# A change to a kernel

A Trainium2 kernel in raw Bass. Each change is traced through the code before it is run; then its result is given, and at the end why.

## The inputs

The reference program's inputs, by name, type and shape:

~~~text
x: float32 [3125, 160]
src: int32 [100000]
dst: int32 [100000]
edge_attr_16: float32 [100000, 16]
edge_attr_3: float32 [100000, 3]
edge_attr_4: float32 [100000, 4]
edge_attr_64: float32 [100000, 64]
node_vec1: float32 [3125, 1]
L0_gnn_Wfc1: float32 [16, 64]
L0_gnn_Wfc2: float32 [64, 192]
L0_gnn_Wsc0: float32 [64, 64]
L0_gnn_Wsc1: float32 [32, 32]
L0_gnn_Wl1_0: float32 [64, 64]
L0_gnn_Wl1_1: float32 [32, 32]
L0_gnn_Wl2_s: float32 [96, 64]
L0_gnn_Wl2_v: float32 [96, 32]
L0_gnn_Wa: float32 [96, 1]
L1_gnn_W_skip0: float32 [64, 96]
L1_gnn_W_skip1: float32 [32, 32]
L1_gnn_W_nl0: float32 [64, 64]
L1_gnn_W_nl1: float32 [32, 32]
L1_gnn_W_fc1: float32 [64, 64]
L1_gnn_W_fc2: float32 [64, 224]
L1_gnn_W_out_s: float32 [96, 96]
L1_gnn_W_out_v: float32 [128, 32]
~~~

## The kernel

This version passes the check below. Parts that the changes do not touch are left out, as marked.

~~~python
from contextlib import ExitStack
import concourse.bass as bass
from concourse import mybir
F32 = mybir.dt.float32
I32 = mybir.dt.int32
ALU = mybir.AluOpType
ACT = mybir.ActivationFunctionType
AX = mybir.AxisListType
N = 3125
E = 100000
S, V = 64, 32
F = S + 3 * V
BN = 125
NB = N // BN
GB = 5
NG = NB // GB
EP = 125
EC = E // EP
TILE = 128
T = 4
STEP = T * TILE
# ... lines 22 to 33 stand in the diff
SIDE = 192
# ... lines 35 to 41 stand in the diff
KEY = (21, 69)
KEEP = (F, SIDE)
OPS = (9, 10)
FIN = (13, 9)
ROOT = (11, 7)
N_W = 31
def gnn_kernel(nc, x, src, dst, edge_attr_16, edge_attr_3, edge_attr_4, edge_attr_64, node_vec1,
               Wfc1, Wfc2, Wsc0, Wsc1, Wl1_0, Wl1_1, Wl2_s, Wl2_v, Wa,
               W_skip0, W_skip1, W_nl0, W_nl1, W_fc1, W_fc2, W_out_s, W_out_v, out):
    with ExitStack() as ctx:
        def sb(name, shape, dt=F32):
            return ctx.enter_context(nc.sbuf_tensor(name, shape, dt))
        def sem(name):
            return ctx.enter_context(nc.semaphore(name))
# ... lines 56 to 61 stand in the diff
        part = sb("part", [128, 1])
        ident = sb("ident", [128, 128])
        ones = sb("ones", [128, 128])
        x_sb = sb("x_sb", [BN, NB * F])
        xp = sb("xp", [BN, NB * F])
        side = sb("side", [BN, NB * SIDE])
        acc = sb("acc", [BN, NB * MW])
        attr = sb("attr", [BN, NB])
# ... lines 70 to 81 left out
        node_s = [sb("node_s0", [S, 2 * S]), sb("node_s1", [S, S + 96])]
        node_v = [sb("node_v0", [96, 192]), sb("node_v1", [96, 192])]
        fc1 = [sb("fc1_0", [S, 2, 128]), sb("fc1_1", [128, 128])]
        fc2 = [sb("fc2_0", [128, 192]), sb("fc2_1", [128, 224])]
# ... lines 86 to 91 stand in the diff
        cum = sb("cum", [NB, 2])
        wgt = sb("wgt", [NB, 2])
        big = sb("big", [NB, 1])
        pre = sb("pre", [EP, 2, NB])
        blk125 = sb("blk125", [128, 2, NSTEP])
        start_f = sb("start_f", [1, NSTEP])
        start_i = [sb("start_i0", [1, NSTEP], I32), sb("start_i1", [1, NSTEP], I32)]
        accoff_i = [sb("accoff_i0", [1, NSTEP], I32), sb("accoff_i1", [1, NSTEP], I32)]
# ... lines 100 to 126 left out
        def carve(whole, at_, *shape):
            n = 1
            for s in shape:
                n *= s
            flat = whole[0:EP, at_:at_ + n]
            return flat if len(shape) == 1 else flat.rearrange(
                "p (a b) -> p a b" if len(shape) == 2 else "p (a b c) -> p a b c",
                **dict(zip("abc", shape)))
        dst_i = acc[:, 0:EC].bitcast(I32)
        src_i = acc[:, EC:2 * EC].bitcast(I32)
        key_i = [dst_i, src_i]
        next_i = acc[:, 2 * EC:3 * EC].bitcast(I32)
        blk = [acc[:, 3 * EC:4 * EC], acc[:, 4 * EC:5 * EC]]
        gflat = gsh[:, :, :, :].rearrange("p b t w -> p (b t w)")
        oh = carve(gflat, 0, EC)
        run = carve(gflat, EC, EC)
# ... lines 143 to 163 stand in the diff
        s_e3 = sem("s_e3")
        s_w = sem("s_w")
        s_iota = sem("s_iota")
        s_const = sem("s_const")
        s_zero = sem("s_zero")
# ... lines 169 to 175 stand in the diff
        s_cum = sem("s_cum")
        s_reach = sem("s_reach")
        s_tab = sem("s_tab")
        s_tabs = sem("s_tabs")
        s_flag = sem("s_flag")
        s_posd = sem("s_posd")
# ... lines 182 to 187 stand in the diff
        s_tail = sem("s_tail")
        s_tailw = sem("s_tailw")
        s_load = [sem("s_load0"), sem("s_load1")]
        s_made = sem("s_made")
        s_row0 = [sem("s_row00"), sem("s_row01")]
        s_meta = sem("s_meta")
        s_metaw = sem("s_metaw")
        s_load1 = [sem(f"s_load1{u}") for u in range(SL)]
        s_made1 = sem("s_made1")
        s_row1 = [sem(f"s_row1{u}") for u in range(SL)]
        scaled = sem("scaled")
        s_clear = sem("s_clear")
# ... lines 200 to 215 left out
        rows_in = [[sem(f"rows_in{k}{u}") for u in range(UN)] for k in range(2)]
        gathered = [[sem(f"gathered{k}{u}") for u in range(SL)] for k in range(2)]
# ... lines 218 to 227 left out
        def turns(eng, body, after, moves=None):
# ... lines 229 to 240 left out
        def before(s, n):
            return isinstance(s, int) and s < n
        def use(u, turn):
            return turn * (UN // SL) + u // SL
        def groups(eng, body):
            body(0)
            with eng.Fori(1, NG) as g:
                body(g)
        def group_of(t, g, width):
            return t[:, bass.ds(g * (GB * width), GB * width)].rearrange("p (b w) -> p b w", w=width)
        @block.sync
        def _(sp):
            last = EC - 1
            kd = dst.rearrange("(p c) -> p c", p=EP)
            ks = src.rearrange("(p c) -> p c", p=EP)
            sp.dma_start(dst_i, kd).then_inc(s_keys, 16)
            sp.dma_start(src_i, ks).then_inc(s_keys, 16)
            nxt = dst[1:1 + (EP - 1) * EC].rearrange("(p c) -> p c", p=EP - 1)
            sp.wait_ge(s_sort, 1)
            sp.dma_start(next_i[0:EP - 1, :], nxt).then_inc(s_keys, 16)
            sp.dma_start(next_i[EP - 1:EP, 0:last], dst[E - EC + 1:E].rearrange("(a c) -> a c", a=1)).then_inc(s_keys, 16)
            sp.dma_start(x_sb[:, :].rearrange("p (b f) -> p b f", f=F), x.rearrange("(b p) f -> p b f", p=BN)).then_inc(s_x, 16)
            with nc.allow_non_contiguous_dma(reason="one number of each node"):
                sp.dma_start(attr[:, :].unsqueeze(2), node_vec1.rearrange("(b p) f -> p b f", p=BN)).then_inc(s_x, 16)
            sp.dma_start(st[:, :, :].rearrange("p g w -> p (g w)"), edge_attr_3.rearrange("(p c) m -> p (c m)", p=EP)).then_inc(s_e3, 16)
            for k, w in enumerate((Wl1_1, Wsc1, W_nl1, W_skip1)):
                for m in range(3):
# ... lines 268 to 291 left out
            d4 = edge_attr_4.rearrange("(p c) f -> p (c f)", p=EP)
            d64 = edge_attr_64.rearrange("(p c) f -> p (c f)", p=EP)
            o0 = ordered[0][0:E, :].rearrange("(p c) w -> p (c w)", p=EP)
            def load(j, u):
                for t, d, w in ((in16, d16, 16), (in4, d4, 4)):
                    sp.dma_start(t[:, u, :, :].rearrange("p c w -> p (c w)"),
                                 d[:, bass.ds(j * (CH * w), CH * w)]).then_inc(s_load[u], 16)
            def store(j, u):
# ... lines 300 to 321 stand in the diff
            def put_table(k, staging):
                sp.wait_ge(s_ev[k], 2 * NB)
                sp.dma_start(table[k].rearrange("(b p) f -> p b f", p=BN),
                             staging[:, :].rearrange("p (b f) -> p b f", f=F)).then_inc(s_table[k], 16)
            def edge_rows(k):
                flat = ordered[k].rearrange("e w -> (e w)")
                n = STEP * ROWW[k]
                def body(s, u, turn):
                    if not before(s, UN):
                        sp.wait_ge(products[k], s * OPS[k] - (UN - 1) * OPS[k])
                    at_ = sp.value_load(start_i[k][0:1, bass.ds(s, 1)], min_val=0, max_val=E * ROWW[k])
                    sp.dma_start(rows[k][:, u, :], flat[bass.ds(at_, n)].rearrange("(p w) -> p w", p=128)).then_inc(rows_in[k][u], 16)
                def moves(s, u, turn):
                    v = u % SL
                    if not before(s, SL):
                        sp.wait_ge(s_row1[v], use(u, turn) * (16 * SC))
                    sp.dma_start(in64[:, v, :, :].rearrange("p c w -> p (c w)"),
# ... lines 339 to 351 stand in the diff
                sp.wait_ge(s_row1[v], 16 * SC * MOVES * (UN // SL))
            edge_rows(1)
            def put(g):
                sp.wait_ge(s_fin[1], (g + 1) * FIN[1])
                sp.dma_start(out.rearrange("(b p) f -> p b f", p=BN)[:, bass.ds(g * GB, GB), :], xn[:, :, :]).then_inc(s_put, 16)
            groups(sp, put)
            sp.wait_ge(s_put, 16 * NG)
        @block.gpsimd
        def _(pool):
            nc.gpsimd.iota(iota_i[:, :], [[1, NSTEP]], base=0, channel_multiplier=0).then_inc(s_iota, 1)
            nc.gpsimd.iota(part_i[:, :], [[1, 1]], base=0, channel_multiplier=1).then_inc(s_iota, 1)
            pool.wait_ge(s_flag, 1)
            unsorted = pool.value_load(flag_i[0:1, 0:1], min_val=0, max_val=E)
            pool.wait_ge(s_posd, 1)
            with pool.If(unsorted != 0):
                with pool.Fori(0, NCH // 2) as i:
                    for u in range(2):
                        pool.wait_ge(s_made, i * 2 + u + 1)
                        pool.sem_inc(passed[1], 1)
# ... lines 371 to 376 stand in the diff
                    pool.wait_ge(rows_in[k][u], (turn + 1) * 16)
                    if not before(s, SL):
                        pool.wait_ge(products[k], s * OPS[k] - (SL - 1) * OPS[k])
                    pool.sem_inc(passed[1], 1)
                    for t in range(T):
                        i_ap = rows[k][:, u, t * ROWW[k] + IDX[k]:t * ROWW[k] + IDX[k] + 1].bitcast(I32)
                        pool.indirect_dma_start(gath[:, u % SL, t * F:(t + 1) * F], None, table[k],
                                                bass.IndirectOffsetOnAxis(ap=i_ap, axis=0)).then_inc(gathered[k][u % SL], 16)
                def moves(s, u, turn):
                    pool.wait_ge(s_made1, s + 1)
                    pool.sem_inc(passed[1], 1)
# ... lines 388 to 394 stand in the diff
                    with pool.Fori(LOOPED, MOVES) as i:
                        for u in range(UN):
                            moves(i * UN + u, u, i)
            edge_gather(0)
# ... lines 399 to 404 left out
        def _(pe):
            def mm(o, l, r, start=True, stop=True):
                return nc.tensor.matmul(o, l, r, start=start, stop=stop)
            def node_prep_group(k, g):
                pe.wait_ge(s_xn[k], g + 1)
                first = isinstance(g, int) and g == 0
                for j in range(GB):
                    if not (first and j < 1):
                        pe.wait_ge(s_xc[k], g * GB + max(j - 1, 0))
                    pe.sem_inc(passed[3], 1)
                    nc.tensor.transpose(pz[0:S, j % 2, 0:BN], xn[:, j, 0:S], ident[0:BN, 0:BN])
                    nc.tensor.transpose(pz[0:96, j % 2, 128:128 + BN], xn[:, j, S:F],
                                        ident[0:BN, 0:BN]).then_inc(s_xt[k], 1)
                for j in range(GB):
                    pe.wait_ge(s_xc[k], g * GB + j + 1)
                    if not (first and j < 1):
                        pe.wait_ge(s_ev[k], g * (2 * GB) + 2 * max(j - 1, 0))
                    for n, (w, c, col) in enumerate(node_columns(k)):
                        rws = S if c == 0 else 96
                        last = mm(pa[0:BN, j % 2, col:col + w.shape[1]], xT[0:rws, j, c, :], w)
                    last.then_inc(s_mm[k], 1)
            def finish_group(k, g):
                first = isinstance(g, int) and g == 0
                vw = 96 if k == 0 else 128
                pe.wait_ge(s_st[k], g + 1)
                for j in range(GB + 1):
                    if j < GB:
# ... lines 432 to 434 left out
                        for m in range(3):
                            last = nc.tensor.transpose(pz[0:vw, j % 2, BN * (m + 1):BN * (m + 2)],
                                                       st[:, j, 96 + vw * m:96 + vw * (m + 1)], ident[0:BN, 0:BN])
                        last.then_inc(s_at[k], 1)
                    if j >= 1:
# ... lines 440 to 445 left out
                        for m in range(3):
                            last = mm(po[:, q, sw + V * m:sw + V * (m + 1)], sT[0:vw, q % 2, BN * (m + 1):BN * (m + 2)],
                                      out_v[k][0:vw, :])
                        last.then_inc(s_ao[k], 1)
            def edge_loop(k):
# ... lines 451 to 455 left out
                def body(s, u, turn):
                    if is_step(s):
# ... lines 458 to 461 left out
                        if k == 0:
                            last = nc.tensor.transpose(pz[0:T * ew, 0, 0:128], flat[:, u % 2, 0:T * ew], ident[:, :])
                        else:
                            for j in range(2):
                                last = nc.tensor.transpose(pz[:, 0, 128 * j:128 * (j + 1)], flat[:, u % 2, 128 * j:128 * (j + 1)], ident[:, :])
                        last.then_inc(transposed[k], 1)
                    s1, b1 = s - 1, (u + 1) % 2
                    if is_step(s1):
# ... lines 470 to 472 left out
                        if k == 0:
                            for j in range(2):
                                last = mm(pz[:, 1, 128 * j:128 * (j + 1)], w1[:, j, :], efT[0:S, b1, 0:128])
                        else:
                            last = mm(pz[:, 1, 0:256], w1[:, :], efT[:, b1, :])
                        last.then_inc(hidden[k], 1)
                    s2, b2 = s - 2, u % 2
                    if is_step(s2):
# ... lines 481 to 483 left out
                        for t in range(T):
                            h = S * (t // 2)
                            last = mm(pw[:, b2, t, 0:ww], hT[h:h + S, b2, t % 2, :], w2[h:h + S, :])
                        last.then_inc(weighted[k], 1)
                    s3, b3 = s - 3, (u + 1) % 2
                    if is_step(s3):
# ... lines 490 to 493 left out
                        for t in range(T):
                            last = mm(pa[0:BN, b3, 0:mw], hot[:, b3, t, :], msg[:, b3, t, 0:mw], start=(t == 0), stop=(t == T - 1))
                        last.then_inc(scattered[k], 1)
                turns(pe, body, 3)
            pe.wait_ge(s_const, 1)
            pe.wait_ge(s_cnt, 1)
            for k in range(2):
                mm(pa[0:NB, 0, k:k + 1], cnt[:, k, :], ones[0:EP, 0:1])
            mm(pa[0:1, 0, 8:9], viol[:, :], ones[0:EP, 0:1]).then_inc(s_tot, 1)
            pe.wait_ge(s_nst, 1)
            mm(pa[0:NB, 0, 16:18], upto[0:NB, 0:NB], nst[:, :]).then_inc(s_cum, 1)
            pe.wait_ge(s_reach, 1)
            for k in range(2):
                mm(pa[0:1, k, 32:32 + NSTEP], wgt[:, k:k + 1], reach[:, k, :])
                mm(pa[:, k, 256:256 + NSTEP], isblk, reach[:, k, :])
                mm(pz[0:EP, k, 0:NB], below[0:EP, 0:EP], cnt[:, k, :], stop=False)
                last = mm(pz[0:EP, k, 0:NB], totb[:, k, 0:EP], below[0:NB, 0:NB], start=False)
            last.then_inc(s_tab, 1)
# ... lines 512 to 519 stand in the diff
                finish_group(0, g)
                node_prep_group(1, g)
            groups(pe, between)
            pe.wait_ge(s_ev[1], 2 * NB)
            edge_loop(1)
            pe.wait_ge(added[1], NSTEP)
            groups(pe, lambda g: finish_group(1, g))
        @block.scalar
        def _(act):
            def node_prep_group(k, g):
                first = isinstance(g, int) and g == 0
                for j in range(GB):
                    act.wait_ge(s_xt[k], g * GB + j + 1)
                    if not first:
                        act.wait_ge(s_mm[k], g * GB + j + 1 - GB)
                    nc.scalar.copy(xT[0:S, j, 0, :], pz[0:S, j % 2, 0:BN])
                    nc.scalar.copy(xT[:, j, 1, :], pz[0:96, j % 2, 128:128 + BN]).then_inc(s_xc[k], 1)
                staging = xp if k == 0 else x_sb
                for j in range(GB):
                    act.wait_ge(s_mm[k], g * GB + j + 1)
                    b = g * GB + j
                    t_out = staging[:, bass.ds(b * F, F)]
                    s_out_ = side[:, bass.ds(b * SIDE, KEEP[k])]
                    if k == 0:
                        a = attr[:, bass.ds(b, 1)]
                        nc.scalar.activation(t_out, pa[0:BN, j % 2, 0:F], ACT.Copy, scale=a).then_inc(s_ev[k], 1)
                        nc.scalar.activation(s_out_, pa[0:BN, j % 2, F:F + KEEP[k]], ACT.Copy, scale=a).then_inc(s_ev[k], 1)
                    else:
                        nc.scalar.copy(t_out, pa[0:BN, j % 2, 0:F]).then_inc(s_ev[k], 1)
                        nc.scalar.copy(s_out_, pa[0:BN, j % 2, F:F + KEEP[k]]).then_inc(s_ev[k], 1)
            def finish_group(k, g):
                first = isinstance(g, int) and g == 0
# ... lines 552 to 561 left out
                    act.wait_ge(s_fin[1], g * FIN[1] + 2)
                    nc.scalar.activation(fs[:, :, 0:S], tm[:, :, 0:S], ACT.Silu)
                    nc.scalar.activation(fs[:, :, S:96], tm[:, :, S:96], ACT.Sigmoid).then_inc(s_act[1], 1)
                act.wait_ge(s_fin[k], g * FIN[k] + ROOT[k])
# ... lines 566 to 572 stand in the diff
                nc.scalar.copy(r[:, :, 0:64], in64[:, v, :, :])
                nc.scalar.copy(r[:, :, 64:68], inmeta[:, v, :, 0:4])
                nc.scalar.copy(r[:, :, 68:70].bitcast(I32), inmeta[:, v, :, 4:6].bitcast(I32)).then_inc(s_made1, 1)
            def edge_loop(k):
                def is_step(s):
                    return not isinstance(s, int) or 0 <= s < NSTEP
                ew = 16 if k == 0 else 64
                def body(s, u, turn):
                    if is_step(s):
                        act.wait_ge(rows_in[k][u], (turn + 1) * 16)
# ... lines 583 to 601 left out
                    if is_step(s2):
# ... lines 603 to 608 left out
                        else:
                            nc.scalar.activation(h, pz[:, 1, 0:256], ACT.Relu).then_inc(activated[k], 1)
                            u2, turn2 = (u - 2) % UN, s2 // UN if isinstance(s2, int) else turn - 1 if u < 2 else turn
                            act.wait_ge(gathered[1][u2 % SL], (use(u2, turn2) + 1) * (16 * T))
                            if not (isinstance(s2, int) and s2 < 2):
                                act.wait_ge(products[1], s2 * OPS[1] - OPS[1])
                            for t in range(T):
                                for m in range(3):
                                    h_m = rows[1][:, u2, t * ROWW[1] + SH[1] + m:t * ROWW[1] + SH[1] + m + 1]
                                    last = nc.scalar.activation(gsh[:, b2, t, m * F:(m + 1) * F], gath[:, u2 % SL, t * F:(t + 1) * F],
# ... lines 619 to 624 stand in the diff
            nc.scalar.mul(node_s[0][:, 0:S], raw_s[:, 0, :], inv8)
            nc.scalar.mul(node_s[0][:, S:2 * S], raw_s[:, 1, :], inv8)
            for m in range(3):
                is_m = comp[:, m:m + 1]
# ... lines 629 to 631 left out
                last = nc.scalar.activation(node_v[1][:, 96 + V * m:96 + V * m + V], raw_v[:, 3, :], ACT.Copy, scale=is_m)
                if m == 2:
                    last.then_inc(s_kron, 1)
# ... lines 635 to 640 left out
            nc.scalar.mul(out_v[1][96:128, :], out_v[1][96:128, :], 2 ** -0.5).then_inc(s_scaled, 1)
            act.wait_ge(s_x, 32)
            def prep(g):
                if not (isinstance(g, int) and g == 0):
# ... lines 645 to 654 stand in the diff
                    act.wait_ge(s_row0[u], turn * (16 * CH))
                c = bass.ds(j * CH, CH)
                r0 = row0[:, u, :, :]
                nc.scalar.copy(r0[:, :, 0:16], in16[:, u, :, :])
                nc.scalar.copy(r0[:, :, 16:20], in4[:, u, :, :])
                ri = r0.bitcast(I32)
# ... lines 661 to 671 stand in the diff
                for u in range(SL):
                    moves(g * UN + LOOPED * UN + u, u, g + LOOPED)
                node_prep_group(1, g)
                for u in range(SL, UN):
                    moves(g * UN + LOOPED * UN + u, u, g + LOOPED)
            groups(act, between)
            edge_loop(1)
            groups(act, lambda g: finish_group(1, g))
        @block.vector
        def _(dve):
            chain = [0]
            def link(ins):
                chain[0] += 1
                ins.then_inc(s_sort, 1)
                dve.wait_ge(s_sort, chain[0])
            tt, ts, stt, cp = nc.vector.tensor_tensor, nc.vector.tensor_scalar, nc.vector.scalar_tensor_tensor, nc.vector.tensor_copy
# ... lines 688 to 690 left out
            nc.vector.memset(ones_row, 1.0)
            nc.vector.memset(ones[:, :], 1.0)
            for k in range(2):
                link(nc.vector.memset(tail[k], 0.0))
            for k in range(2):
                last = nc.vector.memset(tail[k][:, KEY[k]:KEY[k] + 1].bitcast(I32), 2 * N)
            last.then_inc(s_tail, 1)
            link(nc.vector.memset(dst_at, 0))
# ... lines 699 to 704 stand in the diff
            link(stt(comp3[:, :], comp3[:, :], 3.0, iota[0:96, 0:3], ALU.mult, ALU.add))
            ts(comp[:, :], comp3[:, :], part[0:96, 0:1], None, ALU.is_equal)
            ts(ident[:, :], iota[:, 0:128], part[:, 0:1], None, ALU.is_equal)
            ts(below, iota[:, 0:128], part[:, 0:1], None, ALU.is_gt)
# ... lines 709 to 731 stand in the diff
            link(ts(nst[:, :], tot[:, :], 1.0 / STEP, (STEP - 1.0) / STEP - 0.5 + 0.5 / STEP, ALU.mult, ALU.add))
            ts(nst[:, :], nst[:, :], ROUND, ROUND, ALU.add, ALU.subtract).then_inc(s_nst, 1)
            dve.wait_ge(s_nst, 1)
            link(stt(wgt[:, :], nst[:, :], -float(STEP), tot[:, :], ALU.mult, ALU.add))
            link(ts(wgt[:, :], wgt[:, :], big[:, 0:1], None, ALU.add))
            dve.wait_ge(s_cum, 1)
            link(cp(cum[:, :], pa[0:NB, 0, 16:18]))
            for k in range(2):
                ts(totb[:, k, :], ones[0:NB, :], tot[:, k:k + 1], None, ALU.mult)
                last = ts(reach[:, k, :], iota[0:NB, :], cum[:, k:k + 1], None, ALU.is_ge)
            last.then_inc(s_reach, 1)
# ... lines 743 to 749 left out
            nc.vector.memset(oh, 0.0).then_inc(s_tabs, 1)
            dve.wait_ge(s_e3, 16)
            link(tt(sh_all, ea3, ea3, ALU.mult))
            nc.vector.tensor_reduce(tmp, sh_all, AX.X, ALU.add).then_inc(s_sq, 1)
            dve.wait_ge(s_len, 1)
            link(nc.vector.reciprocal(oh, run))
            link(ts(oh, oh, 3 ** 0.5, None, ALU.mult))
            cp(meta[:, :, 4:5].bitcast(I32), dst_i.unsqueeze(2))
# ... lines 758 to 788 stand in the diff
                    return not isinstance(s, int) or 0 <= s < NSTEP
                def add(s, b):
                    at_ = dve.value_load(accoff_i[k][0:1, bass.ds(s, 1)], min_val=0, max_val=(NB - 1) * MW)
                    dve.wait_ge(scattered[k], s + 1)
                    if not (isinstance(s, int) and s < 1):
                        dve.wait_ge(added[k], s)
                    mw = CNT + 1 if k == 0 else MW
                    a = acc[:, bass.ds(at_, mw)]
                    tt(a, a, pa[0:BN, b, 0:mw], ALU.add).then_inc(added[k], 1)
                def body(s, u, turn):
                    if is_step(s):
# ... lines 800 to 819 left out
                        dve.wait_ge(rows_in[k][u], (turn + 1) * 16)
# ... lines 821 to 823 left out
                        ts(kl[:, :], key, blk125[:, k, bass.ds(s, 1)], None, ALU.subtract).then_inc(P, 1)
# ... lines 825 to 827 left out
                        dve.wait_ge(gathered[k][u % SL], (use(u, turn) + 1) * (16 * T))
                        if k == 0:
                            tt(tu[:, :, :], Wt[:, :, 0:96], R[:, :, 16:17].to_broadcast([128, T, 96]), ALU.mult).then_inc(P, 1)
                            tt(tq[:, :, :], Wt[:, :, 96:160], Gs, ALU.mult).then_inc(P, 1)
                            tt(A4, Gv, shv, ALU.mult).then_inc(P, 1)
                            after(1)
                            tt(hot[:, b, :, :], iota[:, 0:BN].unsqueeze(1).to_broadcast([128, T, BN]),
                               kl[:, :].unsqueeze(2).to_broadcast([128, T, BN]), ALU.is_equal).then_inc(P, 1)
                            after(2)
                            tt(M[:, :, 0:S], tu[:, :, 0:S], Gs, ALU.mult).then_inc(P, 1)
                            tt(Mv[:, :, :, S:96], tu[:, :, S:96].unsqueeze(2).to_broadcast([128, T, 3, V]), Gv, ALU.mult).then_inc(P, 1)
                            after(3)
                            tt(Mv[:, :, :, 0:S], tqb, shs, ALU.mult).then_inc(P, 1)
                            after(4)
                            tt(M[:, :, S:F].rearrange("p t (m v) -> p t m v", m=3), A4, wv(160), ALU.mult).then_inc(P, 1)
                        else:
                            dve.wait_ge(scaled, s + 1)
                            X = gsh[:, b, :, :]
# ... lines 846 to 850 left out
                            nc.vector.tensor_reduce(td[:, :, :], d, AX.X, ALU.add).then_inc(P, 1)
                            after(1)
                            tt(hot[:, b, :, :], iota[:, 0:BN].unsqueeze(1).to_broadcast([128, T, BN]),
                               kl[:, :].unsqueeze(2).to_broadcast([128, T, BN]), ALU.is_equal).then_inc(P, 1)
                            tt(A4[:, :, 0:2, :], comps(224, 2), comps(96, 2), ALU.subtract).then_inc(P, 1)
                            tt(A4[:, :, 2:3, :], comps(128, 1), comps(384, 1), ALU.subtract).then_inc(P, 1)
                            tt(M[:, :, 0:S], Wt[:, :, 0:S], Gs, ALU.mult).then_inc(P, 1)
                            tt(Mv[:, :, :, 0:S], X.rearrange("p t (m f) -> p t m f", m=3)[:, :, :, 0:S],
                               Wt[:, :, S:2 * S].unsqueeze(2).to_broadcast([128, T, 3, S]), ALU.mult).then_inc(P, 1)
                            tt(Mv[:, :, :, S:96], Gv, wv(128), ALU.mult).then_inc(P, 1)
                            after(5)
                            tt(M[:, :, S:96], td[:, :, :], Wt[:, :, 160:192], ALU.mult).then_inc(P, 1)
                            tt(Mv[:, :, :, 96:128], A4, wv(192), ALU.mult).then_inc(P, 1)
# ... lines 864 to 867 left out
                dve.wait_ge(added[k], NSTEP)
            def normalise(k, g, n, base):
# ... lines 870 to 872 left out
                for j in range(GB):
                    last = nc.vector.bn_stats(stats[:, j, :], y[:, j, :])
                last.then_inc(C, 1)
                after(n + 1)
                dve.sem_inc(passed[2], 1)
                for j in range(GB):
                    last = nc.vector.bn_aggr(mv[:, j, :], stats[:, j, :])
                last.then_inc(C, 1)
                after(n + 2)
                ts(small[:, 5, :].unsqueeze(2), mv[:, :, 1:2], EPS, None, ALU.add).then_inc(C, 1)
# ... lines 883 to 887 left out
            def between(g):
                first = isinstance(g, int) and g == 0
# ... lines 890 to 896 left out
                ts(small[:, 0, :].unsqueeze(2), a[:, :, CNT:CNT + 1], 1.0, None, ALU.max).then_inc(C, 1)
# ... lines 898 to 901 left out
                cp(st[:, :, 96:384], a[:, :, F:CNT]).then_inc(s_st[0], 1)
# ... lines 903 to 905 left out
                stt(small[:, 2, :], small[:, 1, :], 96 ** -0.5, attr[:, bass.ds(g * GB, GB)], ALU.mult, ALU.mult).then_inc(C, 1)
                after(3)
                tt(small[:, 3, :], small[:, 2, :], small[:, 2, :], ALU.mult).then_inc(C, 1)
                tt(y[:, :, :], group_of(x_sb, g, F), group_of(side, g, SIDE)[:, :, 0:F], ALU.add).then_inc(C, 1)
                dve.wait_ge(s_ao[0], g * GB + GB)
                after(4)
                tt(small[:, 4, :].unsqueeze(2), po[:, :, F:F + 1], small[:, 3, :].unsqueeze(2), ALU.mult).then_inc(C, 1)
                after(6)
                tt(tm[:, :, 0:F], po[:, :, 0:F], small[:, 4, :].unsqueeze(2).to_broadcast([BN, GB, F]), ALU.mult).then_inc(C, 1)
# ... lines 915 to 917 left out
                tt(yv, yv, tm[:, :, S:F].rearrange("p b (m v) -> p b m v", m=3), ALU.add).then_inc(C, 1)
# ... lines 919 to 922 left out
                for j in range(GB):
                    last = scaled_out(j)
                last.then_inc(C, 1)
                after(13)
                cp(group_of(xp, g, F), xn[:, :, :]).then_inc(s_xn[1], 1)
            def last_stage(g):
                first = isinstance(g, int) and g == 0
# ... lines 930 to 941 left out
                ts(sv[:, :, 2, 96:128], av[:, :, 0, 96:128], 1.0 / 32, None, ALU.mult).then_inc(s_st[1], 1)
                dve.wait_ge(s_ao[1], g * GB + GB)
                tt(tm[:, :, :], po[:, :, 0:SIDE], group_of(side, g, SIDE), ALU.add).then_inc(C, 1)
                nc.vector.memset(small[:, 0, :], 0.0).then_inc(C, 1)
                dve.wait_ge(s_act[1], g + 1)
                X = group_of(xp, g, F)
                tt(y[:, :, 0:S], X[:, :, 0:S], fs[:, :, 0:S], ALU.add)
                tv = tm[:, :, 96:192].rearrange("p b (m v) -> p b m v", m=3)
                tt(tv, tv, fs[:, :, S:96].unsqueeze(2).to_broadcast([BN, GB, 3, V]), ALU.mult).then_inc(C, 1)
                after(3)
                tt(y[:, :, S:F].rearrange("p b (v m) -> p b m v", m=3), X[:, :, S:F].rearrange("p b (v m) -> p b m v", m=3), tv,
                   ALU.add).then_inc(C, 1)
                after(4)
                normalise(1, g, 4, base)
                if not first:
                    dve.wait_ge(s_put, 16 * g)
                for j in range(GB):
                    last = scaled_out(j)
                last.then_inc(C, 1)
# ... lines 961 to 967 stand in the diff
            groups(dve, between)
            clear(1)
            edge_loop(1)
            groups(dve, last_stage)
_INS = ["x", "src", "dst", "edge_attr_16", "edge_attr_3", "edge_attr_4", "edge_attr_64", "node_vec1",
# ... lines 973 to 990 left out
~~~

## The check

Each version is built for the chip and then run in the instruction-level simulator with its race detector on. The run must end, and the outputs must be finite and agree with the reference within bounds. A version can fail by a data race, a semaphore race, a deadlock, NaN or inf, wrong values, a read of memory that it has not written, or a refusal by the build. The simulator fills memory that was never written with NaN and refuses most reads of bytes that still belong to an earlier tile. The race detector takes semaphore waits and drains, with what follows from them, as order. Queue order serves between TensorE's matmuls and transposes, except in the row-tile case below; on another engine it does not order a compute instruction's write after an earlier compute instruction's read, whatever the distance. It also counts as data races, when nothing orders them, two engines on one PSUM bank and 32-partition quadrant, reads included; two matmuls from different row tiles of one tiling mode into one bank and quadrant; and two Pool instructions in which different Q7 cores both read or both write the same 16 partitions, the cores being counted from each operand's start partition. A wait on an engine's compute instruction covers its earlier compute instructions. Most reads of SBUF or PSUM bytes last written under another tensor's name are refused, padding included.

## Change 1, to the kernel above

~~~diff
--- before.py
+++ after.py
@@ -22,12 +22,12 @@
 NSTEP = NB + (E - NB) // STEP
 UN = 8
 SL = 4
-CH = 16
+CH = 40
 NCH = EC // CH
 SC = 4
 MOVES = EC // SC // UN
 LOOPED = MOVES - NG
-META = 7
+META = 6
 MW = 480
 CNT = 448
 PW = 256
@@ -35,7 +35,7 @@
 ROUND = 1.5 * 2 ** 23
 EPS = 1e-5
 assert NB * BN == N and EP * EC == E and NSTEP % SL == 0 and NCH * CH == EC and NCH % 2 == 0
-assert MOVES * UN * SC == EC and LOOPED < NSTEP // UN
+assert MOVES * UN * SC == EC and LOOPED < NSTEP // UN and NCH % (2 * NG) == 0 and GB == NB // NG
 ROWW = (22, 70)
 SH = (17, 64)
 IDX = (20, 68)
@@ -56,6 +56,7 @@
         table = [nc.dram_tensor(f"table{k}", (N, F), F32).ap() for k in range(2)]
         ordered = [nc.dram_tensor(f"ordered{k}", (E + STEP, ROWW[k]), F32).ap() for k in range(2)]
         meta_d = nc.dram_tensor("meta", (EP, EC * META), F32).ap()
+        place_d = nc.dram_tensor("place", (EP, EC), I32).ap()
         iota_i = sb("iota_i", [128, NSTEP], I32)
         part_i = sb("part_i", [128, 1], I32)
         iota = sb("iota", [128, NSTEP])
@@ -86,6 +87,8 @@
         out_s = [sb("out_s0", [96, S + 1]), sb("out_s1", [96, 96])]
         out_v = [sb("out_v0", [96, V]), sb("out_v1", [128, V])]
         cnt = sb("cnt", [EP, 2, NB])
+        half = sb("half", [EP, NB])
+        signs = sb("signs", [EP, NB + 1])
         viol = sb("viol", [EP, 1])
         tot = sb("tot", [NB, 2])
         nst = sb("nst", [NB, 2])
@@ -143,21 +146,23 @@
         tmp = carve(gflat, 2 * EC, EC)
         pos_f = carve(gflat, 3 * EC, EC)
         ones_row = acc[:, 5 * EC:6 * EC]
-        meta = acc[:, 6 * EC:(6 + META) * EC].rearrange("p (c m) -> p c m", m=META)
+        meta = acc[:, 6 * EC:12 * EC].rearrange("p (c m) -> p c m", m=META)
         sh_all = meta[:, :, 0:3]
         dst_at = acc[:, 13 * EC:14 * EC].bitcast(I32)
-        pos_i = [dst_at.unsqueeze(2), meta[:, :, 6:7].bitcast(I32)]
+        src_at = acc[:, 12 * EC:13 * EC].bitcast(I32)
         ea3 = st[:, :, :].rearrange("p g w -> p (g w)").rearrange("p (c m) -> p c m", m=3)
         mflat = msg[:, :, :, :].rearrange("p b t w -> p (b t w)")
         row0 = carve(mflat, 0, 2, CH, ROWW[0])
-        in16 = carve(mflat, 704, 2, CH, 16)
-        in4 = carve(mflat, 1216, 2, CH, 4)
+        in16 = carve(mflat, 2 * CH * ROWW[0], 2, CH, 16)
+        in4 = carve(mflat, 2 * CH * (ROWW[0] + 16), 2, CH, 4)
         in64 = carve(gflat, 0, SL, SC, 64)
         inmeta = carve(gflat, SL * SC * 64, SL, SC, META)
         row1 = carve(gflat, SL * SC * (64 + META), SL, SC, ROWW[1])
+        inplace = carve(gflat, SL * SC * (64 + META + ROWW[1]), SL, SC).bitcast(I32)
         pw = ctx.enter_context(nc.psum_tensor("pw", [128, 2, T, PW], F32))
         pz = ctx.enter_context(nc.psum_tensor("pz", [128, 2, 512], F32))
         pa = ctx.enter_context(nc.psum_tensor("pa", [128, 2, 512], F32))
+        placed = pw[0:EP, 0, :, :].rearrange("p (h t) w -> p h (t w)", h=2)[:, :, 0:EC // 2]
         po = pw[0:BN, :, :, :].rearrange("p b t w -> p (b t) w")[:, 0:GB, :]
         s_keys = sem("s_keys")
         s_x = sem("s_x")
@@ -169,7 +174,9 @@
         s_kron = sem("s_kron")
         s_scaled = sem("s_scaled")
         s_sort = sem("s_sort")
+        s_blk = sem("s_blk")
         s_count = sem("s_count")
+        s_signs = sem("s_signs")
         s_cnt = sem("s_cnt")
         s_tot = sem("s_tot")
         s_nst = sem("s_nst")
@@ -182,6 +189,8 @@
         s_pd = sem("s_pd")
         s_pdd = sem("s_pdd")
         s_ps = sem("s_ps")
+        s_term = sem("s_term")
+        s_placed = sem("s_placed")
         s_sq = sem("s_sq")
         s_len = sem("s_len")
         s_shd = sem("s_shd")
@@ -300,22 +309,24 @@
                 sp.wait_ge(s_made, j + 1)
                 sp.sem_inc(passed[0], 1)
                 with sp.If(unsorted == 0):
-                    n = CH // 2 * ROWW[0]
-                    for h in range(2):
-                        sp.dma_start(o0[:, bass.ds(j * (2 * n) + h * n, n)],
-                                     row0[:, u, :, :].rearrange("p c w -> p (c w)")[:, h * n:h * n + n]).then_inc(s_row0[u], 8 * CH)
+                    n = CH // 4 * ROWW[0]
+                    for h in range(4):
+                        sp.dma_start(o0[:, bass.ds(j * (4 * n) + h * n, n)],
+                                     row0[:, u, :, :].rearrange("p c w -> p (c w)")[:, h * n:h * n + n]).then_inc(s_row0[u], 4 * CH)
             sp.wait_ge(s_flag, 1)
             unsorted = sp.value_load(flag_i[0:1, 0:1], min_val=0, max_val=E)
             load(0, 0)
             load(1, 1)
+            sp.wait_ge(s_shd, 2)
+            sp.dma_start(meta_d, meta.rearrange("p c m -> p (c m)")).then_inc(s_metaw, 16)
             with sp.Fori(0, NCH // 2 - 1) as i:
                 for u in range(2):
                     store(i * 2 + u, u)
                     load(i * 2 + u + 2, u)
             for u in range(2):
                 store(NCH - 2 + u, u)
-            sp.wait_ge(s_meta, 1)
-            sp.dma_start(meta_d, meta.rearrange("p c m -> p (c m)")).then_inc(s_metaw, 16)
+            sp.wait_ge(s_meta, 2)
+            sp.dma_start(place_d, src_at).then_inc(s_metaw, 16)
             for u in range(2):
                 sp.wait_ge(s_row0[u], 16 * CH * (NCH // 2))
             sp.wait_ge(s_tailw, 16 * 2 * T)
@@ -339,13 +350,14 @@
                                  d64[:, bass.ds(s * (SC * 64), SC * 64)]).then_inc(s_load1[v], 16)
                     sp.dma_start(inmeta[:, v, :, :].rearrange("p c w -> p (c w)"),
                                  meta_d[:, bass.ds(s * (SC * META), SC * META)]).then_inc(s_load1[v], 16)
+                    sp.dma_start(inplace[:, v, :], place_d[:, bass.ds(s * SC, SC)]).then_inc(s_load1[v], 16)
                 turns(sp, body, 0, moves if k == 0 else None)
                 if k == 0:
                     with sp.Fori(LOOPED, MOVES) as i:
                         for u in range(UN):
                             moves(i * UN + u, u, i)
             put_table(0, xp)
-            sp.wait_ge(s_metaw, 16)
+            sp.wait_ge(s_metaw, 32)
             edge_rows(0)
             put_table(1, x_sb)
             for v in range(SL):
@@ -371,6 +383,12 @@
                         for c in range(CH):
                             pool.indirect_dma_start(ordered[0][0:E, :], bass.IndirectOffsetOnAxis(ap=at[:, u, c:c + 1], axis=0),
                                                     row0[:, u, c, :], None).then_inc(s_row0[u], 16)
+            pool.wait_ge(s_made, NCH)
+            for u in range(2):
+                pool.wait_ge(s_row0[u], 16 * CH * (NCH // 2))
+            pool.wait_ge(s_meta, 2)
+            pool.wait_ge(s_metaw, 32)
+            nc.gpsimd.memset(acc[:, NB // 2 * MW:NB * MW], 0.0).then_inc(s_clear, 1)
             def edge_gather(k):
                 pool.wait_ge(s_table[k], 16)
                 def body(s, u, turn):
@@ -388,7 +406,7 @@
                     v = u % SL
                     for c in range(SC):
                         pool.indirect_dma_start(ordered[1][0:E, :],
-                                                bass.IndirectOffsetOnAxis(ap=inmeta[:, v, c, META - 1:META].bitcast(I32), axis=0),
+                                                bass.IndirectOffsetOnAxis(ap=inplace[:, v, c:c + 1], axis=0),
                                                 row1[:, v, c, :], None).then_inc(s_row1[v], 16)
                 turns(pool, body, 0, moves if k == 0 else None)
                 if k == 0:
@@ -512,8 +530,17 @@
             pe.wait_ge(s_tabs, 1)
             pe.wait_ge(s_w, 16 * N_W)
             pe.wait_ge(s_scaled, 1)
-            groups(pe, lambda g: node_prep_group(0, g))
+            def prep(g):
+                node_prep_group(0, g)
+                for j in range(GB):
+                    pe.wait_ge(s_term, g * GB + j + 1)
+                    for h in range(2):
+                        last = mm(placed[:, h, :], ident[0:EP, 0:EP], tmp[:, h * (EC // 2):(h + 1) * (EC // 2)],
+                                  start=isinstance(g, int) and g * GB + j == 0)
+                    last.then_inc(s_placed, 1)
+            groups(pe, prep)
             pe.wait_ge(s_ev[0], 2 * NB)
+            pe.wait_ge(s_meta, 2)
             edge_loop(0)
             pe.wait_ge(added[0], NSTEP)
             def between(g):
@@ -566,7 +593,7 @@
                 nc.scalar.activation(small[:, 6, :], small[:, 5, :], ACT.Sqrt).then_inc(s_rt[k], 1)
             def moves(s, u, turn):
                 v = u % SL
-                act.wait_ge(s_load1[v], (use(u, turn) + 1) * 32)
+                act.wait_ge(s_load1[v], (use(u, turn) + 1) * 48)
                 if not before(s, SL):
                     act.wait_ge(s_row1[v], use(u, turn) * (16 * SC))
                 r = row1[:, v, :, :]
@@ -619,6 +646,18 @@
                                                                 ACT.Copy, scale=h_m)
                             last.then_inc(scaled, 1)
                 turns(act, body, 2, moves if k == 0 else None)
+            act.wait_ge(s_blk, 1)
+            junk = (run, pos_f)
+            def count(b, u, n):
+                if n is not None:
+                    act.wait_ge(s_signs, n)
+                nc.scalar.activation(junk[u], blk[1], ACT.Sign, bias=half[:, bass.ds(b, 1)],
+                                     accum_out=signs[:, bass.ds(b, 1)]).then_inc(s_signs, 1)
+            for b in range(NB % 2 + 2):
+                count(b, b % 2, b - 1 if b >= 2 else None)
+            with act.Fori(1, NB // 2) as i:
+                for u in range(2):
+                    count(i * 2 + 1 + u, (1 + u) % 2, i * 2 + u)
             act.wait_ge(s_w, 16 * N_W)
             act.wait_ge(s_const, 1)
             inv8, inv32 = S ** -0.5, V ** -0.5
@@ -645,10 +684,12 @@
                     act.wait_ge(s_xt[0], g * GB)
                 nc.scalar.copy(xn[:, :, :], group_of(x_sb, g, F)).then_inc(s_xn[0], 1)
                 node_prep_group(0, g)
+                if isinstance(g, int) and g == 0:
+                    act.wait_ge(s_posd, 1)
+                for i in range(NCH // NG):
+                    assemble(g * (NCH // NG) + i, i % 2, g * (NCH // NG // 2) + i // 2)
             act.wait_ge(s_sq, 1)
             nc.scalar.activation(run, tmp, ACT.Sqrt).then_inc(s_len, 1)
-            groups(act, prep)
-            act.wait_ge(s_posd, 1)
             def assemble(j, u, turn):
                 act.wait_ge(s_load[u], (turn + 1) * 32)
                 if not (isinstance(turn, int) and turn == 0):
@@ -661,11 +702,7 @@
                 nc.scalar.copy(ri[:, :, IDX[0]:IDX[0] + 1], src_i[:, c].unsqueeze(2))
                 nc.scalar.copy(ri[:, :, KEY[0]:KEY[0] + 1], dst_i[:, c].unsqueeze(2))
                 nc.scalar.copy(at[:, u, :], dst_at[:, c]).then_inc(s_made, 1)
-            for u in range(2):
-                assemble(u, u, 0)
-            with act.Fori(1, NCH // 2) as i:
-                for u in range(2):
-                    assemble(i * 2 + u, u, i)
+            groups(act, prep)
             edge_loop(0)
             def between(g):
                 finish_group(0, g)
@@ -699,6 +736,13 @@
             dve.wait_ge(s_iota, 2)
             cp(iota[:, :], iota_i[:, :])
             link(cp(part[:, :], part_i[:, :]))
+            ts(half[:, :], iota[0:EP, 0:NB], -1.0, 0.5, ALU.mult, ALU.add)
+            nc.vector.memset(signs[:, NB:NB + 1], -float(EC))
+            dve.wait_ge(s_keys, 32)
+            link(ts(oh, key_i[1], 1.0 / BN, 0.5 / BN - 0.5, ALU.mult, ALU.add))
+            ts(blk[1], oh, ROUND, ROUND, ALU.add, ALU.subtract).then_inc(s_blk, 1)
+            link(ts(tmp, key_i[0], 1.0 / BN, 0.5 / BN - 0.5, ALU.mult, ALU.add))
+            link(ts(blk[0], tmp, ROUND, ROUND, ALU.add, ALU.subtract))
             r96 = part[0:96, 0:1].to_broadcast([96, 3])
             link(ts(comp3[:, :], r96, 1.0 / 3, -1.0 / 3, ALU.mult, ALU.add))
             link(ts(comp3[:, :], comp3[:, :], ROUND, ROUND, ALU.add, ALU.subtract))
@@ -709,23 +753,24 @@
             ts(upto, iota[:, 0:128], part[:, 0:1], None, ALU.is_ge).then_inc(s_const, 1)
             ts(big[:, :], part[0:NB, :], NB - 1.0, 1e6, ALU.is_equal, ALU.mult)
             ts(isblk, part[0:NB, 0:1].to_broadcast([NB, 128]), NB - 1.0, None, ALU.is_lt)
+            junk = (tmp, oh)
+            def count(b, u, n):
+                if n is not None:
+                    dve.wait_ge(s_count, n)
+                ts(junk[u], blk[0], iota[0:EP, bass.ds(b, 1)], 0.0, ALU.is_equal, ALU.add,
+                   accum_out=cnt[:, 0, bass.ds(b, 1)]).then_inc(s_count, 1)
+            for b in range(NB % 2 + 2):
+                count(b, b % 2, b - 1 if b >= 2 else None)
+            with dve.Fori(1, NB // 2) as i:
+                for u in range(2):
+                    count(i * 2 + 1 + u, (1 + u) % 2, i * 2 + u)
+            dve.wait_ge(s_count, NB)
             dve.wait_ge(s_keys, 64)
-            for k in range(2):
-                link(ts(oh, key_i[k], 1.0 / BN, 0.5 / BN - 0.5, ALU.mult, ALU.add))
-                link(ts(blk[k], oh, ROUND, ROUND, ALU.add, ALU.subtract))
-            junk = (tmp, run)
-            def count(b, first):
-                for k in range(2):
-                    if not first:
-                        dve.wait_ge(s_count, b * 2 + k - 1)
-                    ts(junk[k], blk[k], iota[0:EP, bass.ds(b, 1)], 0.0, ALU.is_equal, ALU.add,
-                       accum_out=cnt[:, k, bass.ds(b, 1)]).then_inc(s_count, 1)
-            count(0, True)
-            with dve.Fori(1, NB) as b:
-                count(b, False)
-            dve.wait_ge(s_count, 2 * NB)
             link(tt(tmp, dst_i, next_i, ALU.is_gt))
-            nc.vector.reduce_sum(viol[:, :], tmp, AX.X).then_inc(s_cnt, 1)
+            nc.vector.reduce_sum(viol[:, :], tmp, AX.X)
+            dve.wait_ge(s_signs, NB)
+            link(tt(cnt[:, 1, :], signs[:, 0:NB], signs[:, 1:NB + 1], ALU.subtract))
+            ts(cnt[:, 1, :], cnt[:, 1, :], 0.5, None, ALU.mult).then_inc(s_cnt, 1)
             dve.wait_ge(s_tot, 1)
             cp(flag_i[0:1, 0:1], pa[0:1, 0, 8:9]).then_inc(s_flag, 1)
             link(cp(tot[:, :], pa[0:NB, 0, 0:2]))
@@ -758,31 +803,41 @@
             cp(meta[:, :, 5:6].bitcast(I32), src_i.unsqueeze(2))
             tt(sh_all, ea3, oh.unsqueeze(2).to_broadcast([EP, EC, 3]), ALU.mult).then_inc(s_shd, 1)
             dve.wait_ge(s_shd, 1)
-            cp(meta[:, :, 3:4], meta[:, :, 0:1])
-            def places(k, sem_chain, done, ready):
-                nc.vector.memset(pos_f, 0.0).then_inc(sem_chain, 1)
-                def one(b, n):
-                    dve.wait_ge(sem_chain, n)
-                    ts(oh, blk[k], iota[0:EP, bass.ds(b, 1)], None, ALU.is_equal).then_inc(sem_chain, 1)
-                    dve.wait_ge(sem_chain, n + 1)
-                    nc.vector.tensor_tensor_scan(run, ones_row, oh, pre[:, k, bass.ds(b, 1)], ALU.mult, ALU.add).then_inc(sem_chain, 1)
-                    dve.wait_ge(sem_chain, n + 2)
-                    tt(tmp, run, oh, ALU.mult).then_inc(sem_chain, 1)
-                    dve.wait_ge(sem_chain, n + 3)
-                    tt(pos_f, pos_f, tmp, ALU.add).then_inc(sem_chain, 1)
-                with dve.Fori(0, NB) as b:
-                    one(b, b * 4 + 1)
-                dve.wait_ge(sem_chain, 4 * NB + 1)
-                ts(pos_i[k], pos_f.unsqueeze(2), -1.0, None, ALU.add).then_inc(done, 1)
-                dve.wait_ge(done, ready)
+            cp(meta[:, :, 3:4], meta[:, :, 0:1]).then_inc(s_shd, 1)
+            def rank(k, b, chain, n):
+                dve.wait_ge(chain, n)
+                ts(oh, blk[k], iota[0:EP, bass.ds(b, 1)], None, ALU.is_equal).then_inc(chain, 1)
+                dve.wait_ge(chain, n + 1)
+                nc.vector.tensor_tensor_scan(run, ones_row, oh, pre[:, k, bass.ds(b, 1)], ALU.mult, ALU.add).then_inc(chain, 1)
+                dve.wait_ge(chain, n + 2)
+                if k == 1 and not before(b, 1):
+                    dve.wait_ge(s_placed, b)
+                return tt(tmp, run, oh, ALU.mult)
             unsorted = dve.value_load(flag_i[0:1, 0:1], min_val=0, max_val=E)
             with dve.If(unsorted != 0):
-                places(0, s_pd, s_pdd, 1)
+                nc.vector.memset(pos_f, 0.0).then_inc(s_pd, 1)
+                with dve.Fori(0, NB) as b:
+                    rank(0, b, s_pd, b * 4 + 1).then_inc(s_pd, 1)
+                    dve.wait_ge(s_pd, b * 4 + 4)
+                    tt(pos_f, pos_f, tmp, ALU.add).then_inc(s_pd, 1)
+                dve.wait_ge(s_pd, 4 * NB + 1)
+                ts(dst_at, pos_f, -1.0, None, ALU.add).then_inc(s_pdd, 1)
+                dve.wait_ge(s_pdd, 1)
             nc.vector.memset(kl[:, :], 0.0).then_inc(s_posd, 1)
-            places(1, s_ps, s_meta, 1)
+            nc.vector.memset(pos_f, 0.0).then_inc(s_ps, 1)
+            def places(b):
+                rank(1, b, s_ps, b * 2 + 1).then_inc(s_term, 1)
+            places(0)
+            with dve.Fori(1, NB) as b:
+                dve.wait_ge(s_term, b)
+                places(b)
+            dve.wait_ge(s_placed, NB)
+            for h in range(2):
+                ts(src_at[:, h * (EC // 2):(h + 1) * (EC // 2)], placed[:, h, :], -1.0, None, ALU.add).then_inc(s_meta, 1)
+            dve.wait_ge(s_meta, 2)
             def clear(k):
-                nc.vector.memset(acc[:, :], 0.0).then_inc(s_clear, 1)
-                dve.wait_ge(s_clear, k + 1)
+                nc.vector.memset(acc[:, 0:NB // 2 * MW] if k == 0 else acc[:, :], 0.0).then_inc(s_clear, 1)
+                dve.wait_ge(s_clear, 2 + k)
             def edge_loop(k):
                 P = products[k]
                 def is_step(s):
@@ -961,7 +1016,7 @@
             dve.wait_ge(s_made, NCH)
             for u in range(2):
                 dve.wait_ge(s_row0[u], 16 * CH * (NCH // 2))
-            dve.wait_ge(s_metaw, 16)
+            dve.wait_ge(s_metaw, 32)
             clear(0)
             link(nc.vector.memset(msg[:, :, :, CNT:CNT + 1], 1.0))
             edge_loop(0)
~~~

### Trace

1. The hunks in diff order.
- Constants: CH 16 to 40, META 7 to 6, two added asserts. NCH = 800/40 = 20.
- New DRAM `place_d`, new SBUF `half` and `signs`.
- `meta` becomes acc slots 6..11 and `src_at` slot 12. `in16`/`in4` move in msg, `inplace` is added in gsh, and `placed` views PSUM `pw`.
- New semaphores `s_blk`, `s_signs`, `s_term`, `s_placed`.
- SP: four stores per chunk, early `meta_d`, later `place_d`, a third load in `moves`, `s_metaw` 32.
- Pool: waits, then a memset of the upper part of acc. The scatter index now comes from `inplace`.
- PE: `prep` also accumulates into `placed`; a wait on `s_meta` 2.
- ACT: `s_load1` 48, Sign counting, `assemble` folded into `prep`.
- DVE: an early wait `s_keys` 32, counting of one key only, `rank`/`places`, split clear, `s_metaw` 32.

2. Carving. acc has 25*480 = 12000 columns = 15*800. Meta occupies 4800..9600, `src_at` 9600..10400, `dst_at` 10400..11200, all disjoint. In msg, row0 takes 2*40*22 = 1760, in16 1280 and in4 320, ending at 3360. msg is sliced to 480 columns for each of 2*4, so at least 3840. In gsh, 1024 + 96 + 1120 + 16 = 2256, inside the 3200 that the carved scratch already uses. These fit.

3. Row stores. n = 10*22 = 220, four pieces make 880 = 40*22. The increment is 4*40 = 160, a multiple of 16, and 640 = 16*CH per chunk. Over ten turns this is 6400, the value waited for. It closes.

4. `assemble` within `prep`: j = g*4 + i, u = i%2, turn = 2g + i//2. For g=0 the turns are 0,0,1,1; for g=2 they are 4,4,5,5; for g=4 they are 8,8,9,9. The last `s_load` wait is 10*32 = 320, against ten loads per slot. Could ACT, PE and DVE wait in a ring? ACT group g needs `s_mm` of PE group g, which PE gives before its `s_term` waits. DVE posts `s_posd` before it first waits on `s_placed`. SP's early `s_shd` 2 needs `s_len`, which ACT posts before `groups(act, prep)`. No ring is found.

5. ACT counting. `half` = 0.5 - b, so Sign sums give #(blk >= b) - #(blk < b). Column 25 is -800. Half the difference of neighbours is the count of block b. Trips: b=0,1,2 with waits none, none, 1; then i=1 gives b=3,4 with waits 2,3; i=11 gives b=23,24 with waits 22,23. Each wait covers the previous use of the same junk buffer. `half` and blk[1] are covered by `s_blk`. DVE's own counts follow the same numbers on tmp and oh, and it reads `signs` only after `s_signs` 25. It closes.

6. The input of those counts. The new lines on DVE are `dve.wait_ge(s_keys, 32)`, then `ts(oh, key_i[1], ...)` and later `ts(tmp, key_i[0], ...)`. Who increments `s_keys`? SP issues four DMAs on it: dst_i +16, src_i +16, then after `sp.wait_ge(s_sort, 1)` the two next_i DMAs, +16 each. The total is 64, and the old code waited for 64, the sum of all four, which cannot be met early. Does 32 mean that dst_i and src_i have landed?

7. That depends on whether the next_i DMAs can be in flight before the wait is passed. Their only gate is `s_sort` 1. DVE posts `s_sort` in `link`; a printed `link(nc.vector.memset(tail[k], 0.0))` stands well before the new wait, as does `link(cp(part...))`. Lines 688 to 690 are left out, but an earlier link there would only open the gate sooner. So `s_sort` is at least 1 before DVE reaches the `s_keys` wait, with no dependence on dst_i or src_i. SP may then issue all four DMAs without waiting for any of them.

8. The Trainium skill's DMA page states that completion is not FIFO per issuing engine, and that two in-flight DMAs sharing one semaphore can fill each other's count. Example: dst_i gives 16, src_i gives 0, next_i gives 16; the count is 32 and src_i is still landing. Also, the last next_i piece covers one partition, whose uneven engine use makes the sequencer post most of its 16 at once by the same page. So the wait for 32 can be met by different increments, and the reads of src_i and dst_i are then not ordered behind their writes. No later printed wait mends this: `dve.wait_ge(s_keys, 64)` comes after the counting loop. This is a finding.

9. `places` on DVE: `s_ps` is 1 after the memset, and each b adds 2; `places(b)` waits 2b+1. oh is rewritten only after `s_term` b, tmp only after `s_placed` b. At b=24 the waits are 49, 50, 51 on `s_ps` and 24 on the others. `s_placed` reaches 25 before `src_at` is written. It closes.

10. PE accumulation. `placed` is 125 x 2 x 400 in banks 0 and 1 of `pw`, each half within one bank. `start` is true only at g=0, j=0, once per bank. Node preparation writes pz and pa, other banks. `edge_loop(0)` writes pw only after `s_meta` 2, which follows DVE's reads. The banks and waits close.

11. Clears. Pool writes acc 5760..12000, DVE 0..5760. Pool waits for `s_made` 20 (ACT's dst_at reads), `s_meta` 2 (DVE) and `s_metaw` 32 (both SP reads). DVE waits for the same reads before its half. `s_clear` is 2 only when both memsets have finished, then 3. GpSimd memset to SBUF is legal.

12. `moves`: three loads give 48 per use, refilled only after `s_row1`. Pool reads `inplace` behind `s_made1`, which ACT posts after its 48 wait. SP starts these loads after `s_metaw` 32, when oh, run and tmp are no longer read. `s_metaw` is waited for only at 32, its full total, so its sharing is harmless, unlike that of `s_keys`.

13. Weighing. The fault found is the partial count of `s_keys`: a wait at 32 among 64 increments from four DMAs that may all be in flight. It is on every build's path and is met early, before any compute on the edges. It shows as a semaphore race at the wait; an unordered read of src_i or dst_i is its consequence and the nearest rival. The doubt is whether the detector counts SP's later DMAs as able to meet the wait. The forecast is a failure by semaphore race.

Verdict before the run: it fails with a semaphore race (chance of passing: 13 in 100).

### Result

The version failed with a semaphore race.

~~~text
SemaphoreRace: DVE (I-6184) waits for semaphore $100 s_keys >= 32, which can be met by SP (I-52) (incremented it to 16), SP (I-53) (incremented it to 32) and also by SP (I-55) (incremented it to 48), SP (I-56) (incremented it to 64): on hardware the wait may pass after either.
~~~

## Why change 1 failed

Another version passed the same check. Against the failing version:

~~~diff
--- before.py
+++ after.py
@@ -165,6 +165,7 @@
         placed = pw[0:EP, 0, :, :].rearrange("p (h t) w -> p h (t w)", h=2)[:, :, 0:EC // 2]
         po = pw[0:BN, :, :, :].rearrange("p b t w -> p (b t) w")[:, 0:GB, :]
         s_keys = sem("s_keys")
+        s_next = sem("s_next")
         s_x = sem("s_x")
         s_e3 = sem("s_e3")
         s_w = sem("s_w")
@@ -266,8 +267,8 @@
             sp.dma_start(src_i, ks).then_inc(s_keys, 16)
             nxt = dst[1:1 + (EP - 1) * EC].rearrange("(p c) -> p c", p=EP - 1)
             sp.wait_ge(s_sort, 1)
-            sp.dma_start(next_i[0:EP - 1, :], nxt).then_inc(s_keys, 16)
-            sp.dma_start(next_i[EP - 1:EP, 0:last], dst[E - EC + 1:E].rearrange("(a c) -> a c", a=1)).then_inc(s_keys, 16)
+            sp.dma_start(next_i[0:EP - 1, :], nxt).then_inc(s_next, 16)
+            sp.dma_start(next_i[EP - 1:EP, 0:last], dst[E - EC + 1:E].rearrange("(a c) -> a c", a=1)).then_inc(s_next, 16)
             sp.dma_start(x_sb[:, :].rearrange("p (b f) -> p b f", f=F), x.rearrange("(b p) f -> p b f", p=BN)).then_inc(s_x, 16)
             with nc.allow_non_contiguous_dma(reason="one number of each node"):
                 sp.dma_start(attr[:, :].unsqueeze(2), node_vec1.rearrange("(b p) f -> p b f", p=BN)).then_inc(s_x, 16)
@@ -536,9 +537,13 @@
                     pe.wait_ge(s_term, g * GB + j + 1)
                     for h in range(2):
                         last = mm(placed[:, h, :], ident[0:EP, 0:EP], tmp[:, h * (EC // 2):(h + 1) * (EC // 2)],
-                                  start=isinstance(g, int) and g * GB + j == 0)
+                                  start=isinstance(g, int) and g * GB + j == 0,
+                                  stop=isinstance(g, int) and g * GB + j == NB - 1)
                     last.then_inc(s_placed, 1)
-            groups(pe, prep)
+            prep(0)
+            with pe.Fori(1, NG - 1) as g:
+                prep(g)
+            prep(NG - 1)
             pe.wait_ge(s_ev[0], 2 * NB)
             pe.wait_ge(s_meta, 2)
             edge_loop(0)
@@ -765,7 +770,7 @@
                 for u in range(2):
                     count(i * 2 + 1 + u, (1 + u) % 2, i * 2 + u)
             dve.wait_ge(s_count, NB)
-            dve.wait_ge(s_keys, 64)
+            dve.wait_ge(s_next, 32)
             link(tt(tmp, dst_i, next_i, ALU.is_gt))
             nc.vector.reduce_sum(viol[:, :], tmp, AX.X)
             dve.wait_ge(s_signs, NB)
~~~

SP issues four DMAs that each add 16 to `s_keys`: `dst_i` and `src_i`, then, after only `sp.wait_ge(s_sort, 1)`, two into `next_i`. The change added `dve.wait_ge(s_keys, 32)` on DVE. A `link` of DVE's own opens the `s_sort` gate before that wait and does not depend on any key having landed, so all four may be in flight. The message lists them: I-52 and I-53, but also I-55 and I-56. Any increments adding up to 32 release DVE, which then reads `key_i[1]` and `key_i[0]`. The passing kernel waited first for 64, the sum of all four, which no subset meets.

The repair gives the `next_i` pair its own `s_next`, waited for at 32. `s_keys` 32 is now the full total of the two key loads. This cures the fault. The repair also sets `stop` only on the last `placed` matmuls on PE and peels the last group out of the loop; that hunk does not touch `s_keys`, and the message does not speak of it.

A chip could be harmed (not run). The Trainium skill's DMA page says completion is not FIFO per issuer and in-flight DMAs sharing a semaphore fill each other's count. If the engine count follows its divisor rule on 125, 125, 124 and 1 by 799, k is 5, 5, 4 and 1, so 11 + 11 + 12 + 15 = 49 is posted at issue, past 32 with no data landed. The deciding rule stands on that page, and the message agrees.

The trace in hindsight. The forecast was right. Steps 6 to 8 decided it: all four increments of `s_keys`, the `s_sort` gate that DVE opens itself, and the DMA page's rule on shared counts. The result settles the doubt of step 13: the checker does count SP's later pair as able to meet the wait. Step 8's example, 16 + 0 + 16, is milder than the page allows, since most of each count may come at issue. Step 2's size of msg is inferred from its slices, and step 4's absence of a ring rests partly on left-out lines. Step 10 looked only at `start`: by the default of `mm`, every `placed` matmul also had `stop=True`, which the repair changes; the run shown does not tell whether the check would have minded. No second fault was named.

To carry over. When a wait on a semaphore shared by several DMAs is lowered from their full total to a partial one, check whether the later DMAs' increments are ordered after that wait or after the increments it counts; if after neither, the partial count proves nothing about the earlier ones.
